# A change to a kernel

A Trainium2 kernel in raw Bass. Each change is traced through the code before it is run; then its result is given, and at the end why.

## The inputs

From the reference program:

~~~python
kernel_name = 'mk_xattn_seq_d2_seqx_r8_897d04'
~~~

The reference program's inputs, by name, type and shape:

~~~text
x: float32 [64, 64, 256]
ctx_2048: float32 [64, 64, 256]
mask_1x1xSxS2_fc1: float32 [1, 1, 64, 64]
mask_Bx1xSxS2_ff1: float32 [64, 1, 64, 64]
mask_BxS2_bf1: bool [64, 64]
L0_xattn_ln1_s: float32 [256]
L0_xattn_ln1_b: float32 [256]
L0_xattn_w_qkv: float32 [256, 768]
L0_xattn_b_qkv: float32 [768]
L0_xattn_w_ao: float32 [256, 256]
L0_xattn_b_ao: float32 [256]
L0_xattn_ln2_s: float32 [256]
L0_xattn_ln2_b: float32 [256]
L0_xattn_w_q: float32 [256, 256]
L0_xattn_b_q: float32 [256]
L0_xattn_w_kv: float32 [256, 512]
L0_xattn_b_kv: float32 [512]
L0_xattn_w_co: float32 [256, 256]
L0_xattn_b_co: float32 [256]
L0_xattn_ln3_s: float32 [256]
L0_xattn_ln3_b: float32 [256]
L0_xattn_w1: float32 [256, 1024]
L0_xattn_b1: float32 [1024]
L0_xattn_w2: float32 [1024, 256]
L0_xattn_b2: float32 [256]
L1_xattn_Wq: float32 [256, 256]
L1_xattn_Wk: float32 [256, 256]
L1_xattn_Wv: float32 [256, 256]
L1_xattn_Wo: float32 [256, 256]
L1_xattn_ln_gamma: float32 [256]
L1_xattn_ln_beta: float32 [256]
L1_xattn_gate: float32 [1]
~~~

## The kernel

This version passes the check below. Parts that the changes do not touch are left out, as marked.

~~~python
from contextlib import ExitStack
import concourse.bass as bass
from concourse import mybir
F32 = mybir.dt.float32
F32R = mybir.dt.float32r
U8 = mybir.dt.uint8
ALU = mybir.AluOpType
ACT = mybir.ActivationFunctionType
AX = mybir.AxisListType
NB, S, H = 64, 64, 256
NH = 16
HD = H // NH
FF = 4 * H
P = 128
TILE = P // S
T = 2
UB = T * TILE
TOK = UB * S
U = NB // UB
KC = H // P
R = 4
BL = 4
NPAIR = NH // 2
HALVES = 2
VW = HD + 1
BANK = 512
EPS = 1e-5
OFF = 10000.0
FAR = 1e30
STAGES = "PABMC"
LAG = {s: n for n, s in enumerate(STAGES)}
FIRST = len(STAGES)
TAIL = len(STAGES) - 1
PJ = ["C.xT", "C.K", "A.zT", "C.Q", "B.V", "M.zT", "B.zT", "B.K", "B.Q", "M.H1", "M.H0", "M.H2", "A.K",
      "A.Q", "M.H3", "A.V", "C.OT", "M.cT", "M.Y0", "C.AO", "B.OT", "M.V", "B.AO", "A.OT", "M.Y1", "A.AO"]
PJ_BANKS = 4
S_USES = ["S_C", "S_B", "T_C", "S_A", "T_B", "T_A"]
ATT = "CBA"
GELU = 4
def unit(stage, i):
    return i - LAG[stage]
def active(stage, i):
    return not isinstance(i, int) or 0 <= unit(stage, i) < U
def starts(stage, i):
    return isinstance(i, int) and unit(stage, i) == 0
def pj_bank(name):
    return PJ.index(name) % PJ_BANKS
def pj_uses(b):
    return PJ[b::PJ_BANKS]
def pj_use(name, i):
    names = pj_uses(pj_bank(name))
    if isinstance(i, int):
        return sum(active(n[0], j) for j in range(i) for n in names) + sum(
            active(n[0], i) for n in names[:names.index(name) + 1])
    return pj_use(name, FIRST) + (i - FIRST) * len(names)
def score_use_before(use, i):
    k = S_USES.index(use)
    if not isinstance(i, int):
        n = S_USES[k - 1]
        return (n, unit(n[2], i) + 1) if k else (n, unit(n[2], i))
    done = [(n, unit(n[2], j) + 1) for j in range(i) for n in S_USES if active(n[2], j)]
    done += [(n, unit(n[2], i) + 1) for n in S_USES[:k] if active(n[2], i)]
    return done[-1] if done else None
def value_use(a, i):
    return ("M.V", i - 1) if a == "C" else (f"{a}.V", i)
def before(a, i):
    if not isinstance(i, int):
        n = ATT.index(a)
        return (ATT[n - 1], unit(ATT[n - 1], i) + 1) if n else (ATT[-1], unit(ATT[-1], i))
    done = [(x, unit(x, j) + 1) for j in range(i) for x in ATT if active(x, j)]
    done += [(x, unit(x, i) + 1) for x in ATT[:ATT.index(a)] if active(x, i)]
    return done[-1] if done else None
def build(nc, d, out):
    ctx = ExitStack()
    with ctx:
        def sb(name, shape, dt=F32):
            return ctx.enter_context(nc.sbuf_tensor(name, shape, dt))
        def ps(name):
            return ctx.enter_context(nc.psum_tensor(name, [P, BANK], F32))
        def sem(name):
            return ctx.enter_context(nc.semaphore(name))
        WCOLS = {"A_qkv": (3 * H, KC), "A_o": (H, KC), "B_q": (H, KC), "B_kv": (2 * H, KC),
# ... lines 83 to 92 left out
        BQ, BK, BV, BH = {"A": 0, "B": 6}, {"A": 2, "B": 20, "C": 16}, {"A": 4, "B": 22, "C": 18}, 8
# ... lines 94 to 103 left out
        z = {"A": sb("z_A", [P, T, H]), "B": sb("z_B", [P, T, H]), "M": sb("z_M", [P, T, H]),
             "C": ctx_c}
# ... lines 106 to 123 left out
        OP = {"A.zT": op["zT_A"], "M.cT": op["cT_C"], "B.zT": op["zT_B"],
              "B.cT": op["cT_B"], "C.xT": op["xT_C"], "M.zT": op["zT_M"],
              "A.OT": op["oT_AC"], "B.OT": op["oT_B"], "C.OT": op["oT_AC"]}
        q2 = sb("q2", [P, KC, UB, 2, S])
        k2 = sb("k2", [P, KC, UB, 2, S])
        vz = {a: sb(f"vz_{a}", [P, T, 2, NPAIR, VW]) for a in "ABC"}
        prob = {"B": sb("prob_B", [P, R, BL, TILE * S]),
                "A": sb("prob_AC", [P, R, BL, TILE * S])}
# ... lines 132 to 138 left out
        s_banks = ctx.enter_context(nc.psum_tensor("s_bank", [P, R, BANK], F32))
# ... lines 140 to 143 left out
        carried, setup_hi, setup_lo = sem("carried"), sem("setup_hi"), sem("setup_lo")
        bias_sum, bias_done, gate_done, masks_done = (sem(n) for n in ("bias_sum", "bias_done", "gate_done", "masks_done"))
        exponents_set, ones_set = sem("exponents_set"), sem("ones_set")
        x_in_s, ctxb_s, ctxc_s, maskb_s, maskc_s = (sem(n) for n in ("x_in_s", "ctxb_s", "ctxc_s", "maskb_s", "maskc_s"))
# ... lines 148 to 172 left out
        LN = {"A": 0, "B": 1, "M": 2, "C": 3}
        LN_STAGE = {"A": "P", "B": "B", "M": "B", "C": "M"}
# ... lines 175 to 180 left out
        def rows(name):
            return d[name].rearrange("(k p) c -> p k c", p=P)
        def flat(t):
            return t.rearrange("p a b c -> p (a b c)")
        bufA, bufB, bufM = flat(prob["A"][:, :, :, :]), flat(prob["B"][:, :, :, :]), flat(g[:, :, :, :])
        bufx, bufy = (t[:, :, :].rearrange("p a b -> p (a b)") for t in (x3, y))
        BATCHES = [[("A_qkv", "A", bufA, 0), ("A_o", None, bufA, 6 * H)],
# ... lines 188 to 196 left out
        def pieces_until(batch):
            return sum(len(b) for b in BATCHES[:batch + 1])
        def row_scale(scaled, k):
            return gate_t[:, 0:1] if scaled == "gate" else lnvec[:, LN[scaled], 0, k:k + 1]
        def of_tile(m, a, r):
            t = r // HALVES
            m = m[:, :, :] if a == "A" else m[:, t * TILE:(t + 1) * TILE, :]
            return m.rearrange("p b k -> p (b k)").unsqueeze(1).broadcast_to([P, BL, TILE * S])
        CARRY = {"A": (pj_bank("A.zT") + 1) % PJ_BANKS, "B": pj_bank("A.OT"),
                 "C": min(set(range(PJ_BANKS)) - {pj_bank("A.OT"), pj_bank("A.AO")})}
        block = ctx.enter_context(nc.Block())
        FEATURE = {"A.Q": ("A.zT", "A_qkv", 0), "A.K": ("A.zT", "A_qkv", H),
# ... lines 209 to 211 left out
        TOKEN = {"A.V": ("A.zT", "A_qkv", 2 * H), "B.V": ("B.cT", "B_kv", H), "M.V": ("M.cT", "C_v", 0),
                 "A.AO": ("A.OT", "A_o", 0), "B.AO": ("B.OT", "B_o", 0), "C.AO": ("C.OT", "C_o", 0)}
        def run(eng, body, first, last):
            for i in range(first, last + 1):
                body(i)
        LAST = U - 1 + TAIL
        @block.sync
        def _(sp):
            def rest(dst, src):
                sp.dma_start(dst, src).then_inc(rest_in, 16)
            def load(batch):
                for b, name, scaled, dst, kc in pieces:
                    if b == batch:
                        sp.dma_start(dst, rows("w_" + name)).then_inc(weights_in[batch], 16)
            def value(x):
                return x if isinstance(x, int) else sp.snap(x)
            def tokens_in(i):
                if active("P", i):
                    u = unit("P", i)
                    if not isinstance(i, int) or u:
                        sp.wait_ge(ln_done["A"], u)
                        sp.wait_ge(xb_done["A"], u)
                    sp.dma_start(x_in[:, :, :], x_d[i]).then_inc(x_in_s, 16)
# ... lines 235 to 278 left out
        def _(pe):
            def carry_shifts(batches, bank):
                for batch, name, scaled, w, kc in pieces:
                    if batch not in batches or scaled not in LN:
                        continue
                    pe.wait_ge(weights_in[batch], 16 * len(BATCHES[batch]))
                    shift = lnvec[:, LN[scaled], 1, :]
                    cols = WCOLS[name][0]
                    at = {"A_qkv": 0, "B_q": 6, "M_1": 8, "C_k": 16, "C_v": 18}[name]
                    for m in range(cols // P):
                        for k in range(KC):
                            last = nc.tensor.matmul(pj[bank][:, at + m:at + m + 1], w[:, k, m * P:(m + 1) * P],
                                                    shift[:, k:k + 1], start=(k == 0), stop=(k == KC - 1))
                last.then_inc(carried, 1)
            def wait_weights(batch):
                pe.wait_ge(setup_lo, pieces_until(batch))
            def claim(name, i):
                n = pj_use(name, i) - 1
                if not isinstance(n, int) or n:
                    pe.wait_ge(pj_free[pj_bank(name)], n)
                return pj[pj_bank(name)]
            def turn(name, src, i):
                bank = claim(name, i)
                for k in range(KC):
                    for t in range(T):
                        at = k * TOK + t * P
                        last = nc.tensor.transpose(bank[:, at:at + P], src[:, t, k * P:(k + 1) * P], ident[:, :])
                last.then_inc(pj_full[pj_bank(name)], 1)
            def parts(x, w):
                return ((x[0], w_hi[w]), (x[1], w_hi[w]), (x[0], w_lo[w]))
            def feature_major(name, i):
                src, w, col = FEATURE[name]
                j = i - 1 if (name, src) == ("C.K", "M.cT") else i
                if src == "B.cT":
                    pe.wait_ge(ctx_low, unit("B", i) + 1)
                else:
                    pe.wait_ge(pj_free[pj_bank(src)], pj_use(src, j))
                bank = claim(name, i)
                for m in range(2):
                    n = 0
# ... lines 319 to 325 left out
            def token_major(name, i):
                src, w, col = TOKEN[name]
                if src == "B.cT":
                    pe.wait_ge(ctx_low, unit("B", i) + 1)
                else:
                    pe.wait_ge(pj_free[pj_bank(src)], pj_use(src, i))
                bank = claim(name, i)
                for t in range(T):
                    n = 0
                    for k in range(KC):
                        for x, wt in parts(OP[src], w):
                            last = nc.tensor.matmul(bank[:, t * H:(t + 1) * H], x[:, k, t * P:(t + 1) * P],
                                                    wt[:, k, col:col + H],
                                                    start=(n == 0), stop=(n == 3 * KC - 1))
                            n += 1
                last.then_inc(pj_full[pj_bank(name)], 1)
            def mlp_out(t, part, i):
                u = unit("M", i)
                pe.wait_ge(h_lo_done, GELU * u + GELU // 2 * (part + 1))
                bank = pj[pj_bank(f"M.Y{t}")] if part else claim(f"M.Y{t}", i)
                for k in range(part * FF // P // 2, (part + 1) * FF // P // 2):
                    for n, (x, wt) in enumerate(((h_hi, w_hi["M_2"]), (h_lo, w_hi["M_2"]), (h_hi, w_lo["M_2"]))):
                        last = nc.tensor.matmul(bank[:, 0:H], x[:, k, t * P:(t + 1) * P],
                                                wt[:, k, :], start=(k == 0 and n == 0),
                                                stop=(k == FF // P - 1 and n == 2))
                if part:
                    last.then_inc(pj_full[pj_bank(f"M.Y{t}")], 1)
            def wait_score_banks(use, i, r):
                if b := score_use_before(use, i):
                    if b[0][0] == "S":
                        pe.wait_ge(masked[b[0][2]], R * (b[1] - 1) + r + 1)
                    else:
                        pe.wait_ge(normed[b[0][2]], T * (b[1] - 1) + r // HALVES + 1)
            def scores(a, t, i):
                if t == 0:
                    for name in (f"{a}.Q", f"{a}.K"):
                        pe.wait_ge(pj_free[pj_bank(name)], pj_use(name, i))
                wait_score_banks(f"S_{a}", i, HALVES * (t + 1) - 1)
                for c in range(KC):
                    for b2 in range(TILE):
                        for half in range(HALVES):
                            rows_ = slice(half * S, (half + 1) * S)
                            bank = s_bank[t * HALVES + half].rearrange(
                                "p (c s b k) -> p c s b k", c=KC, s=2, b=TILE)
                            mm = nc.tensor.matmul(bank[:, c, :, b2, :],
                                                  q2[rows_, c, t * TILE + b2].rearrange("p e q -> p (e q)"),
                                                  k2[rows_, c, t * TILE + b2], start=True, stop=True)
                            if (c, b2) == (KC - 1, TILE - 1):
                                mm.then_inc(scored[a], 1)
            def turn_probs(a, r, i):
                wait_score_banks(f"T_{a}", i, r)
                pe.wait_ge(shifted[a], R * unit(a, i) + r + 1)
                for n in range(BL):
                    last = nc.tensor.transpose(s_bank[r][:, n * P:(n + 1) * P], prob[a][:, r, n, :], ident[:, :])
                last.then_inc(turned[a], 1)
            def values(a, t, i):
                u = unit(a, i)
                if t == 0:
                    name, j = value_use(a, i)
                    pe.wait_ge(pj_free[pj_bank(name)], pj_use(name, j))
                pe.wait_ge(turned_in[a], R * u + HALVES * (t + 1))
                pe.wait_ge(const_in, 16)
                for m in range(NPAIR):
                    half, n = divmod(m, BL)
                    for e in range(2):
                        for b2 in range(TILE):
                            rows_ = slice(b2 * S, (b2 + 1) * S)
                            mm = nc.tensor.matmul(
                                s_banks[e * S:(e + 1) * S, t * HALVES + b2, m * VW:(m + 1) * VW],
                                prob[a][rows_, t * HALVES + half, n, e * S:(e + 1) * S],
                                vz[a][rows_, t, e, m, :], start=True, stop=True)
                            if (m, e) == (NPAIR - 1, 1):
                                mm.then_inc(summed[a], 1)
            def turn_out(a, i):
                name = f"{a}.OT"
                pe.wait_ge(normed[a], T * (unit(a, i) + 1))
                bank = claim(name, i)
                for b in range(UB):
                    last = nc.tensor.transpose(bank[:, b * P:(b + 1) * P],
                                               o[a][:, b].rearrange("p m f -> p (m f)"), ident[:, :])
                last.then_inc(pj_full[pj_bank(name)], 1)
            def body(i):
                if starts("B", i):
                    pe.wait_ge(bias_done, 3)
                if active("C", i):
                    pe.wait_ge(tokens["M"], T * (unit("C", i) + 1))
                    turn("C.xT", x3, i)
                    feature_major("C.K", i)
                if active("A", i):
                    pe.wait_ge(ln_done["A"], unit("A", i) + 1)
                    turn("A.zT", z["A"], i)
                if active("C", i):
                    feature_major("C.Q", i)
                if active("B", i):
                    if starts("B", i):
                        wait_weights(1)
                    token_major("B.V", i)
                if active("C", i):
                    scores("C", 0, i)
                if active("M", i):
                    pe.wait_ge(ln_done["M"], unit("M", i) + 1)
                    turn("M.zT", z["M"], i)
                if active("C", i):
                    scores("C", 1, i)
                if active("B", i):
                    pe.wait_ge(ln_done["B"], unit("B", i) + 1)
                    turn("B.zT", z["B"], i)
                    feature_major("B.K", i)
                    feature_major("B.Q", i)
                if active("M", i):
                    if starts("M", i):
                        wait_weights(2)
                    feature_major("M.H1", i)
                    feature_major("M.H0", i)
                if active("B", i):
                    scores("B", 0, i)
                if active("M", i):
                    feature_major("M.H2", i)
                if active("B", i):
                    scores("B", 1, i)
                if active("C", i):
                    turn_probs("C", 0, i)
                if active("A", i):
                    if starts("A", i):
                        wait_weights(0)
                        pe.wait_ge(bias_done, 1)
                    feature_major("A.K", i)
                if active("C", i):
                    turn_probs("C", 1, i)
                    turn_probs("C", 2, i)
                    turn_probs("C", 3, i)
                if active("A", i):
                    feature_major("A.Q", i)
                if active("C", i):
                    values("C", 0, i)
                    values("C", 1, i)
                if active("M", i):
                    feature_major("M.H3", i)
                if active("A", i):
                    token_major("A.V", i)
                if active("C", i):
                    turn_out("C", i)
                if active("A", i):
                    scores("A", 0, i)
                    scores("A", 1, i)
                if active("M", i):
                    pe.wait_ge(ln_done["C"], unit("M", i) + 1)
                    turn("M.cT", ctx_c, i)
                    if starts("M", i):
                        wait_weights(4)
                    mlp_out(0, 0, i)
                if active("B", i):
                    turn_probs("B", 0, i)
                    turn_probs("B", 1, i)
                if active("C", i):
                    token_major("C.AO", i)
                if active("B", i):
                    turn_probs("B", 2, i)
                    turn_probs("B", 3, i)
                    values("B", 0, i)
                    values("B", 1, i)
                if active("M", i):
                    mlp_out(0, 1, i)
                if active("B", i):
                    turn_out("B", i)
                if active("A", i):
                    turn_probs("A", 0, i)
                    turn_probs("A", 1, i)
                if active("M", i):
                    token_major("M.V", i)
                if active("A", i):
                    turn_probs("A", 2, i)
                    turn_probs("A", 3, i)
                    values("A", 0, i)
                    values("A", 1, i)
                if active("B", i):
                    token_major("B.AO", i)
                if active("A", i):
                    if starts("A", i):
                        claim("A.OT", i)
                        carry_shifts((1, 2), CARRY["B"])
                        pe.wait_ge(bias_done, 2)
                    turn_out("A", i)
                    if starts("A", i):
                        carry_shifts((3,), CARRY["C"])
                if active("M", i):
                    mlp_out(1, 0, i)
                    mlp_out(1, 1, i)
                if active("A", i):
                    token_major("A.AO", i)
            pe.wait_ge(const_in, 16)
            carry_shifts((0,), CARRY["A"])
            run(pe, body, 1, LAST)
        @block.scalar
        def _(act):
            act.wait_ge(const_in, 16)
            def high_weights(batches):
                for batch, name, scaled, w, kc in pieces:
                    if batch not in batches:
                        continue
                    act.wait_ge(weights_in[batch], 16 * len(BATCHES[batch]))
                    if scaled:
                        for k in range(kc):
                            last = nc.scalar.activation(w_hi[name][:, k, :], w[:, k, :], ACT.Copy,
                                                        scale=row_scale(scaled, k))
                    else:
                        last = nc.scalar.activation(w_hi[name][:, :, :], w, ACT.Copy)
                    last.then_inc(setup_hi, 1)
            high_weights((0,))
            act.wait_ge(rest_in, REST)
            nc.scalar.activation(gate_t[:, :], gate[:, :], ACT.Tanh).then_inc(gate_done, 1)
            act.wait_ge(gate_done, 1)
            def high_part(name, i, used_by=None, bias_cols=None):
                if used_by and (not isinstance(i, int) or pj_use(used_by[0], used_by[1])):
                    act.wait_ge(pj_full[pj_bank(used_by[0])], pj_use(used_by[0], used_by[1]))
                act.wait_ge(pj_full[pj_bank(name)], pj_use(name, i))
                bank = pj[pj_bank(name)]
                hi = OP[name][0]
                if bias_cols is None:
                    last = nc.scalar.activation(hi[:, :, :].rearrange("p k t -> p (k t)"), bank[:, :], ACT.Copy)
                else:
                    turned_o = bank[:, :].rearrange("p (b e q) -> p e b q", b=UB, e=2)
                    for e in range(KC):
                        last = nc.scalar.activation(hi[:, e, :].rearrange("p (b q) -> p b q", b=UB), turned_o[:, e],
                                                    ACT.Identity, bias=bias[:, bias_cols + e:bias_cols + e + 1])
                last.then_inc(hi_done[name], 1)
            def high_ctx(i):
                u = unit("B", i)
                if u:
                    act.wait_ge(pj_full[pj_bank("B.K")], pj_use("B.K", i - 1))
                act.wait_ge(ctxb_s, 16 * (u + 1))
                nc.scalar.activation(OP["B.cT"][0][:, :, :], ctx_b[:, :, :], ACT.Copy).then_inc(hi_done["B.cT"], 1)
            def wait_scores_before(a, i):
                if b := before(a, i):
                    act.wait_ge(scored[b[0]], R * b[1])
            def queries(a, i):
                name = f"{a}.Q"
                act.wait_ge(pj_full[pj_bank(name)], pj_use(name, i))
                q_all = pj[pj_bank(name)][:, :].rearrange("p (m b q) -> p m b q", m=KC, b=UB)
                for e in range(2):
                    if a == "C":
                        last = nc.scalar.activation(q2[:, :, :, e, :], q_all, ACT.Copy, scale=qscale[:, e:e + 1])
                    else:
                        for m in range(KC):
                            last = nc.scalar.activation(q2[:, m, :, e, :], q_all[:, m], ACT.Identity,
                                                        bias=qbias[:, "AB".index(a), e, m:m + 1],
                                                        scale=qscale[:, e:e + 1])
                last.then_inc(pj_free[pj_bank(name)], 1)
            def keys(a, i):
                name = f"{a}.K"
                wait_scores_before(a, i)
                act.wait_ge(pj_full[pj_bank(name)], pj_use(name, i))
                k_all = pj[pj_bank(name)][:, :].rearrange("p (m b k) -> p m b k", m=KC, b=UB)
                for s in range(2):
                    for m in range(KC):
                        last = nc.scalar.activation(k2[:, m, :, s, :], k_all[:, m], ACT.Identity,
                                                    bias=kbias[:, "ABC".index(a), s, m:m + 1],
                                                    scale=parity[:, 2 + s:3 + s])
                last.then_inc(pj_free[pj_bank(name)], 1)
            def exps(a, r, i):
                act.wait_ge(turned[a], R * unit(a, i) + r + 1)
                nc.scalar.activation(prob[a][:, r, :, :].rearrange("p n k -> p (n k)"), s_bank[r][:, :],
                                     ACT.Exp).then_inc(turned_in[a], 1)
            def normalised(l, src, i):
                u, n = unit(LN_STAGE[l], i), LN[l]
                act.wait_ge(ln_shift[l], u + 1)
                for t in range(T):
                    last = nc.scalar.activation(z[l][:, t, :], src[:, t, :], ACT.Identity,
                                                bias=mrstd[:, n, t:t + 1], scale=rstd[:, n, t:t + 1])
                last.then_inc(ln_done[l], 1)
            def gelus(m, i):
                name = f"M.H{m}"
                u = unit("M", i)
                act.wait_ge(pj_full[pj_bank(name)], pj_use(name, i))
                if not isinstance(i, int) or u:
                    act.wait_ge(h_lo_done, GELU * (u - 1) + m + 1)
                bank = pj[pj_bank(name)]
                for k in range(2):
                    c = BH + 2 * m + k
                    last = nc.scalar.activation(g[:, m, k, :], bank[:, k * TOK:(k + 1) * TOK],
                                                ACT.Gelu_apprx_tanh, bias=bias[:, c:c + 1])
                last.then_inc(pj_free[pj_bank(name)], 1)
            def body(i):
                if active("B", i):
                    high_ctx(i)
                if active("C", i):
                    high_part("C.xT", i, ("C.Q", i - 1))
                    keys("C", i)
                    queries("C", i)
                if active("A", i):
                    high_part("A.zT", i, ("A.V", i - 1))
                if active("B", i):
                    normalised("B", x1, i)
                if active("M", i):
                    high_part("M.zT", i, ("M.H3", i - 1))
                if active("B", i):
                    high_part("B.zT", i, ("B.Q", i - 1))
                    keys("B", i)
                    queries("B", i)
                if active("M", i):
                    if starts("M", i):
                        act.wait_ge(setup_lo, pieces_until(4))
                    gelus(0, i)
                    gelus(1, i)
                    gelus(2, i)
                if active("C", i):
                    exps("C", 0, i)
                if active("M", i):
                    normalised("C", ctx_c, i)
                if active("C", i):
                    exps("C", 1, i)
                    exps("C", 2, i)
                    exps("C", 3, i)
                if active("A", i):
                    keys("A", i)
                    queries("A", i)
                if active("M", i):
                    gelus(3, i)
                if active("C", i):
                    high_part("C.OT", i, ("A.AO", i - 1), BV["C"])
                if active("M", i):
                    high_part("M.cT", i, ("C.K", i))
                if active("B", i):
                    exps("B", 0, i)
                    exps("B", 1, i)
                    exps("B", 2, i)
                    exps("B", 3, i)
                    if starts("B", i):
                        high_weights((4,))
                    high_part("B.OT", i, ("B.AO", i - 1), BV["B"])
                if active("P", i):
                    normalised("A", x_in, i)
                if active("A", i):
                    exps("A", 0, i)
                    exps("A", 1, i)
                    exps("A", 2, i)
                    exps("A", 3, i)
                    if starts("A", i):
                        high_weights((1, 2))
                    high_part("A.OT", i, ("C.AO", i), BV["A"])
                    if starts("A", i):
                        high_weights((3,))
# ... lines 668 to 671 left out
        def _(dve):
# ... lines 673 to 678 left out
            def low_weights(batch):
                for n, (b, name, scaled, w, kc) in enumerate(pieces):
                    if b != batch:
                        continue
                    dve.wait_ge(setup_hi, n + 1)
                    hi = w_hi[name][:, :, :].bitcast(F32)
                    if scaled:
                        for k in range(kc):
                            last = nc.vector.scalar_tensor_tensor(w_lo[name][:, k, :], w[:, k, :], row_scale(scaled, k),
                                                                  hi[:, k, :], ALU.mult, ALU.subtract)
                    else:
                        last = nc.vector.tensor_tensor(w_lo[name][:, :, :], w, hi, ALU.subtract)
                    last.then_inc(setup_lo, 1)
            def finish_biases(stage, done):
                dve.wait_ge(carried, done)
                c0, c1 = {"A": (0, 6), "B": (6, 16), "C": (16, 20)}[stage]
                bank = pj[CARRY[stage]]
                nc.vector.tensor_tensor(bias[:, c0:c1], bank[:, c0:c1], bias_in[:, c0:c1], ALU.add).then_inc(bias_sum, 1)
                if stage == "A":
                    nc.vector.tensor_copy(bias[:, 20:24], bias_in[:, 20:24]).then_inc(bias_sum, 1)
                dve.wait_ge(bias_sum, done + 1)
                for e in range(2):
                    if stage != "C":
                        nc.vector.tensor_scalar(qbias[:, "AB".index(stage), e, :], bias[:, BQ[stage]:BQ[stage] + KC],
                                                qscale[:, e:e + 1], None, ALU.mult)
                    last = nc.vector.tensor_scalar(kbias[:, "ABC".index(stage), e, :], bias[:, BK[stage]:BK[stage] + KC],
                                                   parity[:, 2 + e:3 + e], None, ALU.mult)
                last.then_inc(bias_done, 1)
            def low_part(name, i, bias_cols=None):
                dve.wait_ge(hi_done[name], unit(name[0], i) + 1)
                bank = pj[pj_bank(name)]
                hi, lo = OP[name]
                hi = hi[:, :, :].bitcast(F32)
                if bias_cols is None:
                    last = nc.vector.tensor_tensor(lo[:, :, :].rearrange("p k t -> p (k t)"), bank[:, :],
                                                   hi.rearrange("p k t -> p (k t)"), ALU.subtract)
                else:
                    turned_o = bank[:, :].rearrange("p (b e q) -> p e b q", b=UB, e=2)
                    for e in range(KC):
                        last = nc.vector.scalar_tensor_tensor(
                            lo[:, e, :].rearrange("p (b q) -> p b q", b=UB), turned_o[:, e],
                            bias[:, bias_cols + e:bias_cols + e + 1],
                            hi[:, e, :].rearrange("p (b q) -> p b q", b=UB), ALU.add, ALU.subtract)
                last.then_inc(pj_free[pj_bank(name)], 1)
            def low_ctx(i):
                dve.wait_ge(hi_done["B.cT"], unit("B", i) + 1)
                hi, lo = OP["B.cT"]
                nc.vector.tensor_tensor(lo[:, :, :], ctx_b[:, :, :], hi[:, :, :].bitcast(F32),
                                        ALU.subtract).then_inc(ctx_low, 1)
            def value_rows(a, name, i):
                dve.wait_ge(pj_full[pj_bank(name)], pj_use(name, i))
                dst = vz[a][:, :, :, :, :].rearrange("p t e m v -> p (t e m) v")[:, :, 0:HD]
                nc.vector.tensor_copy(dst, pj[pj_bank(name)][:, :].rearrange("p (n f) -> p n f", f=HD)).then_inc(
                    pj_free[pj_bank(name)], 1)
            def mask_scores(a, r, i):
                dve.wait_ge(scored[a], R * unit(a, i) + r + 1)
                m, f = {"A": (maskA, ALU.mult), "B": (maskB, ALU.mult), "C": (maskC_off, ALU.add)}[a]
                nc.vector.tensor_tensor(prob[a][:, r, :, :], s_bank[r][:, :].rearrange("p (n k) -> p n k", n=BL),
                                        of_tile(m, a, r), f).then_inc(masked[a], 1)
            def row_max(a, r, i):
                dve.wait_ge((masked if a == "C" else offset)[a], R * unit(a, i) + r + 1)
                nc.vector.tensor_reduce(rmax[a][:, r, :], prob[a][:, r, :, :].rearrange("p n (b k) -> p (n b) k", b=TILE),
                                        AX.X, ALU.max).then_inc(maxed[a], 1)
            def normalise(a, t, i):
                u = unit(a, i)
                dve.wait_ge(summed[a], TILE * (T * u + t + 1))
                sums = s_banks[:, t * HALVES:(t + 1) * HALVES, 0:NPAIR * VW].rearrange(
                    "p b (m v) -> p b m v", v=VW)
                nc.vector.reciprocal(rden[a][:, t, :, :], sums[:, :, :, HD]).then_inc(inverted[a], 1)
                dve.wait_ge(inverted[a], T * u + t + 1)
                nc.vector.tensor_tensor(
                    o[a][:, t * TILE:(t + 1) * TILE, :, :], sums[:, :, :, 0:HD],
                    rden[a][:, t, :, :].unsqueeze(3).broadcast_to([P, TILE, NPAIR, HD]),
                    ALU.mult).then_inc(normed[a], 1)
            def tokens_out(stage, bank_use, dst, residual, i):
                dve.wait_ge(pj_full[pj_bank(bank_use)], pj_use(bank_use, i))
                nc.vector.tensor_tensor(dst[:, :, :].rearrange("p t c -> p (t c)"), pj[pj_bank(bank_use)][:, :],
                                        residual[:, :, :].rearrange("p t c -> p (t c)"),
                                        ALU.add).then_inc(tokens[stage], 1)
            def mlp_tokens(t, i):
                name = f"M.Y{t}"
                dve.wait_ge(pj_full[pj_bank(name)], pj_use(name, i))
                nc.vector.tensor_tensor(x3[:, t, :], pj[pj_bank(name)][:, 0:H], xb["M"][:, t, :],
                                        ALU.add).then_inc(tokens["M"], 1)
                dve.wait_ge(tokens["M"], T * unit("M", i) + t + 1)
                free(name)
            def moments(l, src, u):
                n = LN[l]
                for t in range(T):
                    last = nc.vector.bn_stats(stats[:, n, t, :], src[:, t, :])
                last.then_inc(ln_stats[l], 1)
                if u:
                    dve.wait_ge(ln_shift[l], u)
                dve.wait_ge(ln_stats[l], u + 1)
                for t in range(T):
                    last = nc.vector.bn_aggr(mv[:, n, t, :], stats[:, n, t, :])
                last.then_inc(ln_aggr[l], 1)
                dve.wait_ge(ln_aggr[l], u + 1)
                nc.vector.tensor_scalar(mean_neg[:, n, :], mv[:, n, :, 0], -1.0, None, ALU.mult)
                nc.vector.tensor_scalar(var_eps[:, n, :], mv[:, n, :, 1], EPS, None, ALU.add).then_inc(ln_mv[l], 1)
            def body(i):
                if active("A", i):
                    if starts("A", i):
                        dve.wait_ge(rest_in, REST)
                        nc.vector.tensor_scalar(maskA_off[:, :, :], maskA[:, :, :], 1.0, OFF, ALU.subtract,
                                                ALU.mult).then_inc(masks_done, 1)
                        dve.wait_ge(gate_done, 1)
                        low_weights(0)
                        finish_biases("A", 1)
                if active("C", i):
                    low_part("C.xT", i)
                if active("B", i):
                    low_ctx(i)
                    dve.wait_ge(tokens["A"], unit("B", i) + 1)
                    moments("B", x1, unit("B", i))
                    value_rows("B", "B.V", i)
                if active("A", i):
                    low_part("A.zT", i)
                if active("C", i):
                    dve.wait_ge(maskc_off_s, unit("C", i) + 1)
                    mask_scores("C", 0, i)
                    mask_scores("C", 1, i)
                if active("M", i):
                    low_part("M.zT", i)
                if active("C", i):
                    mask_scores("C", 2, i)
                if active("B", i):
                    low_part("B.zT", i)
                    if starts("B", i):
                        low_weights(2)
                        low_weights(3)
                if active("M", i):
                    if starts("M", i):
                        low_weights(4)
                if active("B", i):
                    dve.wait_ge(maskb_s, 32 * (unit("B", i) + 1))
                    if unit("B", i):
                        dve.wait_ge(offset["B"], R * unit("B", i))
                    nc.vector.tensor_scalar(maskB_off[:, :, :], maskB[:, :, :], 1.0, OFF, ALU.subtract,
                                            ALU.mult).then_inc(maskb_off_s, 1)
                if active("C", i):
                    row_max("C", 0, i)
                    mask_scores("C", 3, i)
                    row_max("C", 1, i)
                    row_max("C", 2, i)
                    row_max("C", 3, i)
                if active("M", i):
                    dve.wait_ge(ctxc_s, 16 * (unit("M", i) + 1))
                    moments("C", ctx_c, unit("M", i))
                if active("B", i):
                    dve.wait_ge(maskb_s, 32 * (unit("B", i) + 1))
                    mask_scores("B", 0, i)
                    mask_scores("B", 1, i)
                if active("M", i):
                    dve.wait_ge(maskc_s, 16 * (unit("M", i) + 1))
                    nc.vector.tensor_scalar(maskC_off[:, :, :], maskC[:, :, :], 1.0, FAR, ALU.subtract,
                                            ALU.mult).then_inc(maskc_off_s, 1)
                if active("B", i):
                    mask_scores("B", 2, i)
                    mask_scores("B", 3, i)
                    row_max("B", 0, i)
                if active("P", i):
                    dve.wait_ge(x_in_s, 16 * (unit("P", i) + 1))
                    moments("A", x_in, unit("P", i))
                if active("M", i):
                    high_h(0, i)
                    high_h(1, i)
                if active("B", i):
                    row_max("B", 1, i)
                    row_max("B", 2, i)
                    row_max("B", 3, i)
                if active("C", i):
                    normalise("C", 0, i)
                if active("M", i):
                    high_h(2, i)
                if active("C", i):
                    normalise("C", 1, i)
                if active("M", i):
                    high_h(3, i)
                if active("C", i):
                    low_part("C.OT", i, BV["C"])
                if active("A", i):
                    mask_scores("A", 0, i)
                    value_rows("A", "A.V", i)
                    mask_scores("A", 1, i)
                    mask_scores("A", 2, i)
                    row_max("A", 0, i)
                    mask_scores("A", 3, i)
                if active("B", i):
                    normalise("B", 0, i)
                if active("A", i):
                    row_max("A", 1, i)
                if active("B", i):
                    normalise("B", 1, i)
                if active("M", i):
                    low_part("M.cT", i)
                if active("A", i):
                    row_max("A", 2, i)
                    row_max("A", 3, i)
                    if starts("A", i):
                        finish_biases("B", 2)
                if active("B", i):
                    low_part("B.OT", i, BV["B"])
                if active("C", i):
                    if unit("C", i):
                        dve.wait_ge(stored, 16 * unit("C", i))
                    tokens_out("C", "C.AO", y, x3, i)
                    dve.wait_ge(tokens["C"], unit("C", i) + 1)
                    free("C.AO")
                if active("M", i):
                    dve.wait_ge(xb_done["M"], unit("M", i) + 1)
                    mlp_tokens(0, i)
                if active("A", i):
                    normalise("A", 0, i)
                    normalise("A", 1, i)
                if active("M", i):
                    value_rows("C", "M.V", i)
                if active("B", i):
                    dve.wait_ge(xb_done["B"], unit("B", i) + 1)
                    if unit("B", i):
                        dve.wait_ge(xb_done["M"], unit("B", i))
                        dve.wait_ge(ln_done["M"], unit("B", i))
                    tokens_out("B", "B.AO", x2, xb["B"], i)
                    dve.wait_ge(tokens["B"], unit("B", i) + 1)
                    free("B.AO")
                    moments("M", x2, unit("B", i))
                if active("A", i):
                    low_part("A.OT", i, BV["A"])
                    if starts("A", i):
                        low_weights(1)
                        finish_biases("C", 3)
                if active("M", i):
                    mlp_tokens(1, i)
                if active("A", i):
                    dve.wait_ge(xb_done["A"], unit("A", i) + 1)
                    if unit("A", i):
                        dve.wait_ge(xb_done["B"], unit("A", i))
                        dve.wait_ge(ln_done["B"], unit("A", i))
                    tokens_out("A", "A.AO", x1, xb["A"], i)
                    dve.wait_ge(tokens["A"], unit("A", i) + 1)
                    free("A.AO")
            def free(name):
                nc.vector.nop().then_inc(pj_free[pj_bank(name)], 1)
            def high_h(m, i):
                u = unit("M", i)
                if not isinstance(i, int) or u:
                    dve.wait_ge(pj_full[pj_bank("M.Y1")], pj_use("M.Y1", i - 1))
                dve.wait_ge(pj_free[pj_bank(f"M.H{m}")], pj_use(f"M.H{m}", i))
                nc.vector.tensor_copy(h_hi[:, 2 * m:2 * m + 2, :], g[:, m, :, :]).then_inc(h_hi_done, 1)
            run(dve, body, 0, LAST)
        @block.gpsimd
        def _(pool):
            nc.gpsimd.memset(half[:, :], -0.5).then_inc(exponents_set, 1)
            pool.wait_ge(exponents_set, 1)
            def rstds(l, i, stage):
                n, u = LN[l], unit(stage, i)
                if u:
                    pool.wait_ge(ln_done[l], u)
                pool.wait_ge(ln_mv[l], u + 1)
                nc.gpsimd.tensor_tensor(rstd[:, n, :], var_eps[:, n, :], half[:, :], ALU.pow).then_inc(ln_rstd[l], 1)
                pool.wait_ge(ln_rstd[l], u + 1)
                nc.gpsimd.tensor_tensor(mrstd[:, n, :], mean_neg[:, n, :], rstd[:, n, :],
                                        ALU.mult).then_inc(ln_shift[l], 1)
            def residual(stage, src, k, u):
                nc.gpsimd.tensor_tensor(xb[stage][:, :, :], src[:, :, :],
                                        brow[:, k, :].unsqueeze(1).broadcast_to([P, T, H]),
                                        ALU.add).then_inc(xb_done[stage], 1)
            def add_offset(a, r, i):
                pool.wait_ge(masked[a], R * unit(a, i) + r + 1)
                p3 = prob[a][:, r, :, :]
                nc.gpsimd.tensor_tensor(p3, p3, of_tile(maskA_off if a == "A" else maskB_off, a, r),
                                        ALU.add).then_inc(offset[a], 1)
            def shift(a, r, i):
                pool.wait_ge(maxed[a], R * unit(a, i) + r + 1)
                p3 = prob[a][:, r, :, :].rearrange("p n (b k) -> p (n b) k", b=TILE)
                nc.gpsimd.tensor_tensor(p3, p3, rmax[a][:, r, :].unsqueeze(2).broadcast_to(
                    [P, BL * TILE, S]), ALU.subtract).then_inc(shifted[a], 1)
            def low_h(m, i):
                u = unit("M", i)
                pool.wait_ge(h_hi_done, GELU * u + m + 1)
                nc.gpsimd.tensor_tensor(h_lo[:, 2 * m:2 * m + 2, :], g[:, m, :, :],
                                        h_hi[:, 2 * m:2 * m + 2, :].bitcast(F32), ALU.subtract).then_inc(h_lo_done, 1)
            def body(i):
                if active("A", i):
                    if starts("A", i):
                        pool.wait_ge(rest_in, REST)
                        pool.wait_ge(masks_done, 2)
                if active("B", i):
                    rstds("B", i, "B")
                    residual("B", x1, 1, unit("B", i))
                if active("A", i):
                    residual("A", x_in, 0, unit("A", i))
                if active("C", i):
                    shift("C", 0, i)
                    shift("C", 1, i)
                    shift("C", 2, i)
                if active("M", i):
                    rstds("C", i, "M")
                if active("C", i):
                    shift("C", 3, i)
                if active("B", i):
                    pool.wait_ge(maskb_off_s, unit("B", i) + 1)
                    add_offset("B", 0, i)
                    add_offset("B", 1, i)
                    add_offset("B", 2, i)
                    add_offset("B", 3, i)
                    shift("B", 0, i)
                if active("M", i):
                    low_h(0, i)
                if active("B", i):
                    shift("B", 1, i)
                    shift("B", 2, i)
                if active("P", i):
                    rstds("A", i, "P")
                if active("B", i):
                    shift("B", 3, i)
                if active("M", i):
                    low_h(1, i)
                    low_h(2, i)
                    low_h(3, i)
                if active("A", i):
                    add_offset("A", 0, i)
                    add_offset("A", 1, i)
                    shift("A", 0, i)
                    add_offset("A", 2, i)
                    add_offset("A", 3, i)
                    shift("A", 1, i)
                    shift("A", 2, i)
                    shift("A", 3, i)
                if active("B", i):
                    rstds("M", i, "B")
                    if active("M", i):
                        pool.wait_ge(tokens["M"], T * (unit("M", i) + 1))
                    residual("M", x2, 2, unit("B", i))
            run(pool, body, 0, LAST)
CONST_COLS = [P, 4, 8 * KC, 24]
REST = 16 * (1 + 2 + 1)
def kernel(**inputs):
    import numpy as np
    import concourse.bacc as bacc
    from concourse.bass_utils import run_bass_kernel_spmd
    a = {k: np.asarray(v) for k, v in inputs.items()}
    L0, L1 = "L0_xattn_", "L1_xattn_"
    def by_parity(w):
        v = w.reshape(KC, HALVES, 2, 2, HD, *w.shape[1:])
        return v.transpose(3, 1, 0, 2, 4, *range(5, v.ndim)).reshape(w.shape)
    def columns(vectors):
        return np.concatenate(vectors).reshape(-1, P).T
    feature = np.arange(P)
    arrays = {
        "x": a["x"], "ctx_2048": a["ctx_2048"],
        "ctx_features": a["ctx_2048"].reshape(U, TOK, KC, P).transpose(0, 2, 3, 1), "mask_1x1xSxS2_fc1": a["mask_1x1xSxS2_fc1"],
        "mask_Bx1xSxS2_ff1": a["mask_Bx1xSxS2_ff1"], "mask_BxS2_bf1": a["mask_BxS2_bf1"],
        "constants": np.concatenate([
            np.eye(P, dtype=np.float32),
            np.stack([feature // n % 2 == e for n in (HD, 2 * HD) for e in range(2)], 1).astype(np.float32),
            columns([a[L0 + "ln1_s"], a[L0 + "ln1_b"], a[L0 + "ln2_s"], a[L0 + "ln2_b"],
                     a[L0 + "ln3_s"], a[L0 + "ln3_b"], a[L1 + "ln_gamma"], a[L1 + "ln_beta"]]),
            columns([a[L0 + "b_qkv"][:2 * H], by_parity(a[L0 + "b_qkv"][2 * H:]), a[L0 + "b_q"],
                     a[L0 + "b1"], np.zeros(2 * H, np.float32),
                     a[L0 + "b_kv"][:H], by_parity(a[L0 + "b_kv"][H:])])], 1),
        "rows": np.concatenate([a[L0 + "b_ao"], a[L0 + "b_co"], a[L0 + "b2"]])[None],
        "w_A_qkv": np.concatenate([a[L0 + "w_qkv"][:, :2 * H], by_parity(a[L0 + "w_qkv"][:, 2 * H:].T).T], 1),
        "w_A_o": by_parity(a[L0 + "w_ao"]),
        "w_B_q": a[L0 + "w_q"],
        "w_B_kv": np.concatenate([a[L0 + "w_kv"][:, :H], by_parity(a[L0 + "w_kv"][:, H:].T).T], 1),
        "w_B_o": by_parity(a[L0 + "w_co"]),
        "w_M_1": a[L0 + "w1"], "w_M_2": a[L0 + "w2"],
        "w_C_q": a[L1 + "Wq"].T, "w_C_k": a[L1 + "Wk"].T, "w_C_v": by_parity(a[L1 + "Wv"]).T,
        "w_C_o": by_parity(a[L1 + "Wo"].T),
    }
    arrays[L1 + "gate"] = a[L1 + "gate"]
    nc = bacc.Bacc("TRN2", target_bir_lowering=False, num_devices=1)
    arrays = {k: np.ascontiguousarray(v) for k, v in arrays.items()}
    d = {k: nc.dram_tensor("in_" + k, v.shape, mybir.dt.from_np(v.dtype), kind="ExternalInput").ap()
         for k, v in arrays.items()}
    out = nc.dram_tensor("out", (NB, S, H), F32, kind="ExternalOutput").ap()
    build(nc, d, out)
    r = run_bass_kernel_spmd(nc, [{"in_" + k: v for k, v in arrays.items()}], core_ids=[0])
    return r.results[0]["out"]
~~~

## The check

Each version is built for the chip and then run in the instruction-level simulator with its race detector on. The run must end, and the outputs must be finite and agree with the reference within bounds. A version can fail by a data race, a semaphore race, a deadlock, NaN or inf, wrong values, a read of memory that it has not written, or a refusal by the build. The simulator fills memory that was never written with NaN and refuses most reads of bytes that still belong to an earlier tile.

## Change 1, to the kernel above

~~~diff
--- before.py
+++ after.py
@@ -489,6 +489,8 @@
                 if active("B", i):
                     turn_out("B", i)
                 if active("A", i):
+                    if starts("A", i):
+                        carry_shifts((1, 2), CARRY["B"])
                     turn_probs("A", 0, i)
                     turn_probs("A", 1, i)
                 if active("M", i):
@@ -501,18 +503,14 @@
                 if active("B", i):
                     token_major("B.AO", i)
                 if active("A", i):
-                    if starts("A", i):
-                        claim("A.OT", i)
-                        carry_shifts((1, 2), CARRY["B"])
-                        pe.wait_ge(bias_done, 2)
                     turn_out("A", i)
+                if active("M", i):
+                    mlp_out(1, 0, i)
+                    mlp_out(1, 1, i)
+                if active("A", i):
+                    token_major("A.AO", i)
                     if starts("A", i):
                         carry_shifts((3,), CARRY["C"])
-                if active("M", i):
-                    mlp_out(1, 0, i)
-                    mlp_out(1, 1, i)
-                if active("A", i):
-                    token_major("A.AO", i)
             pe.wait_ge(const_in, 16)
             carry_shifts((0,), CARRY["A"])
             run(pe, body, 1, LAST)
@@ -906,7 +904,6 @@
                     low_part("A.OT", i, BV["A"])
                     if starts("A", i):
                         low_weights(1)
-                        finish_biases("C", 3)
                 if active("M", i):
                     mlp_tokens(1, i)
                 if active("A", i):
@@ -917,6 +914,8 @@
                     tokens_out("A", "A.AO", x1, xb["A"], i)
                     dve.wait_ge(tokens["A"], unit("A", i) + 1)
                     free("A.AO")
+                    if starts("A", i):
+                        finish_biases("C", 3)
             def free(name):
                 nc.vector.nop().then_inc(pj_free[pj_bank(name)], 1)
             def high_h(m, i):
~~~

### Trace

1. The hunks in order.
   - PE, before `turn_probs("A", 0, i)`: adds `carry_shifts((1, 2), CARRY["B"])` in A's first iteration.
   - PE, at `turn_out("A", i)`: removes `claim("A.OT", i)`, the old carry and `pe.wait_ge(bias_done, 2)`. It also moves `carry_shifts((3,), CARRY["C"])` behind `token_major("A.AO", i)`.
   - DVE: removes `finish_biases("C", 3)` after `low_weights(1)`.
   - DVE: adds it after `free("A.AO")`.

2. Bank numbers from `PJ.index(name) % 4`: A.zT is 2, A.OT is 23 % 4 = 3, and A.AO is 25 % 4 = 1. So `CARRY["A"]` = 3, `CARRY["B"]` = 3 and `CARRY["C"]` = min({0, 2}) = 0. A starts at i = 1. There only P and A are active, so B, M and C blocks do nothing. The uses of bank 3 at i = 1 are A.V (index 15, use 1) and A.OT (index 23, use 2).

3. Does the moved last carry upset bank 0? At i = 1 its only use is A.K, read by ACT `keys`, which increments `pj_free[0]` to 1. `scores("A", 0, i)` waits for that, so the carry write into columns 16..19 follows it. The next use is B.V at i = 2, whose claim needs only `pj_free[0]` >= 1. However `body(2)` opens with `pe.wait_ge(bias_done, 3)`, which orders the read in `finish_biases("C", 3)` before B.V.

4. Does the move make a cycle? PE issues A.AO and then increments `carried` to 3. DVE does `tokens_out("A", ...)`, which needs A.AO's `pj_full[1]`, then waits for `carried` >= 3. A.AO waits for `pj_free[3]` >= 2, from `low_part("A.OT")`, earlier on DVE. PE's wait for `bias_done` 3 is in the next body. No cycle shows here; the batch loads on SP are left out.

5. Does removing `pe.wait_ge(bias_done, 2)` let A.OT overwrite the carry sums? `turn_out` waits for `normed["A"]` >= 2. On DVE, `finish_biases("B", 2)` comes before `normalise("A", 0, i)`, and its own `dve.wait_ge(bias_sum, done + 1)`, value 3, holds DVE until the bank read completed. The two `normed` increments follow, so A.OT's write is ordered after it. `carried` also goes 1, 2, 3 as before.

6. Does removing `claim("A.OT", i)` matter? `turn_out` still claims bank 3 itself, so the transposes remain protected. The carry now has no claim of its own. It writes `pj[3][:, 6:16]`: B_q at 6..7 and M_1 at 8..15. The bank's last content is A.V, 512 columns, written by `token_major("A.V", i)`.

7. Who reads A.V, and what orders that read before the carry? The reader is DVE `value_rows("A", "A.V", i)`, copying the whole bank and incrementing `pj_free[3]` to 1. The PE instructions between A.V and the carry are `scores("A", 0, i)` and `scores("A", 1, i)`.
   - Their waits are `pj_free[1]` >= 1 and `pj_free[0]` >= 1, for A.Q and A.K, both signalled by ACT.
   - `score_use_before("S_A", 1)` has an empty list, so there is no bank wait.
   - `carry_shifts` waits only for `weights_in[1]` and `weights_in[2]`, incremented by load DMAs. SP's ordering of those loads is partly left out, but the printed waits name no A.V release.

8. Where is DVE meanwhile? It runs `mask_scores("A", 0, i)`, which needs `scored["A"]` >= 1, a product of PE work issued after A.V. Only then does it reach `value_rows`. PE can finish `scores("A", 1, i)` and begin the carry while DVE is still masking or copying. The first waits that could imply the copy are in `turn_probs` (`shifted["A"]`) and later `values` (`pj_free[3]`), all behind the carry on PE.

9. Consequence: TensorE writes columns 6..15 against VectorE's read of the same bytes. The Trainium skill's PSUM page says that TensorE and VectorE accesses to one bank and quadrant at the same time are a collision, and that a guard must go by bank and quadrant. If the carry wins outright, A.V's columns 6..15 hold bias sums in `vz_A`, giving wrong values.

10. Weighing: the changes to bank 0, A.OT and the C biases hold. The unordered pair is the early carry into bank 3 against `value_rows("A", "A.V", 1)`. It is met in A's first iteration, before any output can be compared, so a data race is the forecast, with wrong values as the weaker alternative.

Verdict before the run: it fails with a data race (chance of passing: 4 in 100).

### Result

The version failed with a data race.

~~~text
PsumBankConflict: PSUM bank conflict (core 0): DVE READ(pj3) and the earlier PE WRITE(pj3) both use PSUM bank 7, partitions 0-31, and nothing orders them: the earlier instruction is PE instruction #71 and engine DVE is only synchronized with PE instructions through #59.
Prior Instruction I-386 :  PE Matmult out=[dt.float32@pj3_set+7:[[512, 128], [1, 1]]] in=[dt.float32@consts_set+138:[[172, 128], [1, 1]], dt.float32@prob_B_set+128:[[2048, 128], [1, 128]]] start_tensor_calc=True stop_tensor_calc=False tile_size=(128, 128) tile_position=(0, 0) 
Current Instruction I-12874 : DVE TensorCopy wait:S[pj_full3]>=1 out=[dt.float32@vz_A_set:[[544, 128], [17, 32], [1, 16]]] in=[dt.float32@pj3_set:[[512, 128], [1, 512]]]  update:S[pj_free3]++1
~~~

## Trying a fix

Steps 7 and 8 found this. PE instruction #71 is the early carry's write to `pj3`, bank 7; the DVE TensorCopy into `vz_A` is `value_rows`, and DVE is ordered only through PE #59. The carry needs `pj_free3` >= 1 first, which `claim("A.OT", i)` supplies.

~~~diff
--- before.py
+++ after.py
@@ -491,4 +491,5 @@
                 if active("A", i):
                     if starts("A", i):
+                        claim("A.OT", i)
                         carry_shifts((1, 2), CARRY["B"])
                     turn_probs("A", 0, i)
~~~

`pj_use("A.OT", 1)` is 2, so the claim waits for 1, the increment of `value_rows` on its completed copy. DVE needs `scored["A"]` and `pj_full3` for it, both from PE work already issued, so no cycle arises through them. The later claim in `turn_out` stays harmless, and A.K's release orders the bank 0 carry. The remaining risk is the left-out SP loads: one that waits for work behind the early carry would deadlock, or a second race may have been hidden. Chance of passing: 86 in 100.

The patched version passed the check.

The pass confirms that the restored claim orders the early carry behind the copy, and that no second fault appears in the check; the patched version was not run on a chip. The patch cures the fault and adds no more order than it needs. It gives up the start of the carry before A.V is copied, while the early place, the dropped `bias_done` wait and both later C moves stay.

## Why change 1 failed

The deciding rule is in the Trainium skill's PSUM page: TensorE and VectorE on one bank and quadrant at once raise `PSUM_COLLISION` and may return wrong data. Before the change, two waits for `pj_free[3]` >= 1 stood ahead of the carry: the one in `values("A", 0, i)` and then `claim("A.OT", i)`. The change moved the carry ahead of the first and removed the second, so nothing held PE until the copy's release. A run of the failing version on the chip could end with that error or with wrong data, and a carry that wins would also corrupt `vz_A` (not run).

The trace in hindsight. Steps 7 and 8 decided it, and they hold. Step 5's closure holds as well: `normed["A"]` >= 2 follows the `bias_sum` wait of 3, and the patched version passes without the removed `bias_done` wait. It keeps the later batch 3 carry and the later `finish_biases("C", 3)`, so steps 3 and 4 raise no complaint from the checker. Step 4 left the SP loads open because their lines are left out; the pass shows no deadlock through them.

To carry over. When a scratch write into a shared PSUM bank is moved earlier or loses its claim, find the bank's previous user and check that a wait that implies the end of that user's read, directly or through other waits, still precedes the write; a later claim by the next user does not cover it.
